# A change to a kernel

A Trainium2 kernel in raw Bass. Each change is traced through the code before it is run; then its result is given, and at the end why.

## The inputs

From the reference program:

~~~python
kernel_name = 'mk_gnn_preln_d1_gnn_r8_1ac952'
~~~

The reference program's inputs, by name, type and shape:

~~~text
x: float32 [6250, 128]
src: int32 [206250]
dst: int32 [206250]
edge_attr_50: float32 [206250, 50]
L0_gnn_fw1: float32 [50, 128]
L0_gnn_fb1: float32 [128]
L0_gnn_fw2: float32 [128, 128]
L0_gnn_fb2: float32 [128]
L0_gnn_aw1: float32 [128, 128]
L0_gnn_ab1: float32 [128]
L0_gnn_aw2: float32 [128, 128]
L0_gnn_ab2: float32 [128]
L0_gnn_ow1: float32 [128, 128]
L0_gnn_ob1: float32 [128]
L0_gnn_ow2: float32 [128, 128]
L0_gnn_ob2: float32 [128]
~~~

## The kernel

This version passes the check below. Parts that the changes do not touch are left out, as marked.

~~~python
import numpy as np
import concourse.bass as bass
from concourse import mybir
from contextlib import ExitStack
P = 128
F = 128
NG = 50
N_NODES = 6250
N_EDGES = 206250
NODE_TILES = -(-N_NODES // P)
CH = 7
N_CHUNKS = NODE_TILES // CH
CHC = CH * P
STAT_PARTS = ((0, 3), (3, N_CHUNKS))
TPG = 4
GC = TPG * P
L = 2 * TPG
PAIR_EDGES = L * P
PAIRS = -(-N_EDGES // PAIR_EDGES)
EDGE_TILES = PAIRS * L
XG = 5
SETS = 4
# ... lines 23 to 59 stand in the diff
    return c + (1 + AHEAD - d)
def gnn_layer(nc, x, src_t, dst_t, attr_t, fw1, fb1, fw2, fb2, aw1, ab1, aw2, ab2, ow1, ob1, ow2, ob2, out):
    f32, i32, bf16 = mybir.dt.float32, mybir.dt.int32, mybir.dt.bfloat16
    ALU, ACT, AX = mybir.AluOpType, mybir.ActivationFunctionType, mybir.AxisListType
    table = nc.dram_tensor("node_table", [NODE_TILES * P, F], f32).ap()
    def node_rows(t, first, n):
        return t[first * P:(first + n) * P, :].rearrange("(p t) f -> p t f", t=n)
    with ExitStack() as ctx:
        def sb(name, shape, dt=f32):
            return ctx.enter_context(nc.sbuf_tensor(name, shape, dt))
        def sem(name):
            return ctx.enter_context(nc.semaphore(name))
# ... lines 72 to 78 left out
        cols = sb("cols", [P, 3])
        rows = sb("rows", [P, 3, F])
        fb2_part = sb("fb2_part", [P, 3, F], bf16)
        fb2_rest = sb("fb2_rest", [P, 2, F])
        fb2_rows = sb("fb2_rows", [P, TPG, F], bf16)
        xs = sb("xs", [P, NODE_TILES, F])
# ... lines 85 to 91 stand in the diff
        src = sb("src", [P, EDGE_TILES], i32)
        other = sb("other", [P, EDGE_TILES])
        base_i = sb("base_i", [1, PAIRS], i32)
# ... lines 95 to 99 left out
        attr = sb("attr", [P, 2 * PART * GC])
        xg = sb("xg", [P, XG, L, F])
        hid = sb("hid", [P, 4, GC])
        msg = sb("msg", [P, 2, 2, L, F])
        sums = sb("sums", [P, SETS, 2, F])
# ... lines 105 to 111 stand in the diff
        same, same_last = (spare[:, EDGE_TILES + i * (EDGE_TILES // 2):EDGE_TILES + (i + 1) * (EDGE_TILES // 2)].bitcast(bf16)
                           for i in range(2))
        low, high, least, fit = (spare[:, 2 * EDGE_TILES + i * PAIRS:2 * EDGE_TILES + (i + 1) * PAIRS] for i in range(4))
# ... lines 115 to 117 left out
        r_dst = r_all[:, 0:EDGE_TILES]
        r_dst_i = msg[:, 1, :, :, :].rearrange("p b j f -> p (b j f)").bitcast(i32)[:, 0:EDGE_TILES]
        r_msg_s = msg[:, 0, 0, 0, :]
# ... lines 121 to 132 stand in the diff
            sem(n) for n in ("s_pool", "s_set", "s_base", "s_rel", "s_cover", "s_left"))
# ... lines 134 to 140 stand in the diff
        e_gathered = [sem(f"e_gathered{r}") for r in range(EARLY_PAIRS)]
# ... lines 142 to 151 stand in the diff
        a_l1, a_mid, a_l2, a_res, a_out = (sem(n) for n in ("a_l1", "a_mid", "a_l2", "a_res", "a_out"))
        def edges_left(eng):
            eng.wait_ge(s_left, 1)
            return eng.value_load(n_left[0:1, 0:1], min_val=0, max_val=(EDGE_TILES + PAIRS) * P)
# ... lines 156 to 162 stand in the diff
            sp.dma_start(dst_i, dst_t).then_inc(s_dst, 16)
            for name, a in (("fw2_s", fw2), ("ow1_s", ow1), ("ow2_s", ow2)):
# ... lines 165 to 191 stand in the diff
                sp.dma_start(r_dst_i, dst_t).then_inc(r_din, 16)
                with sp.Fori(0, PAIRS) as q:
                    with sp.Fori(0, 2) as half:
                        with sp.Fori(0, TPG) as j:
                            t = q * L + half * TPG + j
                            sp.wait_ge(r_msg, t + 1)
                            sp.sem_inc(r_taken, 1)
# ... lines 199 to 204 left out
        def _(pool):
            pool.memset(ident[:, :], 0.0).then_inc(s_pool, 1)
            pool.iota(iota[:, :], pattern=[[1, RW]], base=0, channel_multiplier=0,
                      allow_small_or_imprecise_dtypes=True).then_inc(s_pool, 1)
            pool.wait_ge(s_pool, 2)
# ... lines 210 to 230 stand in the diff
                    pool.wait_ge(r_in, t * 32 + 32)
                    pool.wait_ge(r_msg, t + 1)
                    pool.sem_inc(r_taken, 1)
                    pool.indirect_dma_start(r_x, None, table[:, :],
                                            bass.IndirectOffsetOnAxis(ap=r_src[:, 0:1], axis=0)).then_inc(r_gat, 16)
        @block.scalar
        def _(act):
            for name, a in (("aw1_s", aw1), ("aw2_s", aw2)):
                act.dma_start(w[name][:, :], a).then_inc(s_node_wts, 16)
            for i, b in enumerate((fb2, ab2, ob2)):
# ... lines 241 to 249 stand in the diff
                m = moments[:, 2, STAT_PARTS[k][0] * CH:STAT_PARTS[k][1] * CH]
                act.activation(m, m, ACT.Sqrt).then_inc(s_std, 1)
            def relu_ln(c, b):
                act.wait_ge(s_tr, run(c, 2))
                act.wait_ge(s_hx, run(c, 2))
                for j in range(CH):
                    t = c * CH + j
# ... lines 257 to 266 stand in the diff
            act.wait_ge(s_rstd, 1)
            relu_ln(0, 0)
# ... lines 269 to 272 left out
            act.wait_ge(s_rstd, 2)
# ... lines 274 to 278 left out
            act.activation(e_moments[:, 2, :], e_moments[:, 2, :], ACT.Sqrt).then_inc(s_std, 1)
            def silu_hid(q):
                for h in range(2):
                    g = 2 * q + h
                    act.wait_ge(hid_sum, run(q))
                    act.wait_ge(fil_done, run(g, 4))
                    act.activation(hid[:, g % 4, :], hid_ps[h], ACT.Silu, bias=cols[:, 0:1]).then_inc(hid_done, 1)
            def mask(tiles, b, signal):
                for j in range(L):
# ... lines 288 to 340 stand in the diff
                def link(i):
                    step[0] += 1
                    i.then_inc(s_step, 1)
                    dve.wait_ge(s_step, step[0])
# ... lines 345 to 350 left out
                dve.tensor_scalar(m[:, 2, :], m[:, 2, :], 1.0 / F, EPS, ALU.mult, ALU.add).then_inc(s_var, 1)
            def scales_of(m, n_std):
# ... lines 353 to 355 left out
                dve.wait_ge(s_step, step[0])
                dve.scalar_tensor_tensor(out=m[:, 3, :], in0=m[:, 0, :], scalar=-0.5, in1=m[:, 2, :],
                                         op0=ALU.mult, op1=ALU.mult).then_inc(s_rstd, 1)
            def transposed(c):
                dve.wait_ge(s_tr, run(c))
                dve.wait_ge(s_l1, run(c, 1))
                dve.tensor_copy(hT[:, :], tr_ps[:, 0:CHC]).then_inc(s_hT, 1)
            def add_h(c, b):
                dve.wait_ge(s_h, run(c))
                xc = xs[:, c * CH:(c + 1) * CH, :]
                dve.tensor_tensor(xc, xc, hs[:, b, :, :], ALU.add).then_inc(s_hx, 1)
# ... lines 367 to 373 left out
            for k, (first, last) in enumerate(STAT_PARTS):
                for c in range(first, last):
                    dve.wait_ge(s_x[c], 16 * len(chunk_outs(c)))
# ... lines 377 to 382 left out
                dve.wait_ge(s_step, step[0])
                part = moments[:, :, first * CH:last * CH]
                moments_of(stats[:, first * CH:last * CH, :], part)
                scales_of(part, k + 1)
# ... lines 387 to 393 stand in the diff
            for c in range(N_CHUNKS):
                if c + 1 < N_CHUNKS:
# ... lines 396 to 406 left out
            dve.memset(agg[:, :], 0.0).then_inc(s_set, 1)
# ... lines 408 to 448 left out
            dve.tensor_scalar(n_left[:, :], left_ps, -1.0, float((EDGE_TILES + PAIRS) * P), ALU.mult,
                              ALU.add).then_inc(s_left, 1)
            for t in range(EARLY_PAIRS * L):
                if t % L == 0:
                    dve.wait_ge(e_gathered[t // L], 16 * L)
# ... lines 454 to 456 left out
            dve.wait_ge(s_step, step[0])
            moments_of(stats[:, 0:EARLY_PAIRS * L, :], e_moments)
            scales_of(e_moments, 3)
            dve.wait_ge(s_hx, run(N_CHUNKS - 1))
# ... lines 461 to 463 left out
            dve.wait_ge(s_tab, 16 * (AHEAD + table_writes(N_CHUNKS - 1)))
            def one_hot_first(b, q, signal):
                dve.tensor_tensor(onehot[:, b, 0, :], iota[:, 0:WIN],
                                  ends[:, 0, q:q + 1].to_broadcast([P, WIN]), ALU.is_equal).then_inc(signal, 1)
            def one_hot_last(b, q, signal):
                dve.scalar_tensor_tensor(out=onehot[:, b, 1, :], in0=iota[:, 0:WIN], scalar=ends[:, 1, q:q + 1],
# ... lines 470 to 545 stand in the diff
                dve.wait_ge(r_din, 16)
                dve.tensor_copy(r_dst, r_dst_i).then_inc(r_key, 1)
                dve.wait_ge(r_key, 2)
                with dve.Fori(0, EDGE_TILES) as t:
                    dve.wait_ge(r_gat, t * 16 + 16)
                    dve.wait_ge(r_fil, t + 1)
                    dve.wait_ge(r_win, t * R_WINDOWS + 1)
                    dve.tensor_tensor(r_msg_s, fil_ps[0][:, 0:P], r_x, ALU.mult).then_inc(r_msg, 1)
                    for k in range(R_WINDOWS):
                        dve.wait_ge(r_win, t * R_WINDOWS + (k + 1))
# ... lines 556 to 575 stand in the diff
                    i = pe.matmul(l1_ps[:, a:b], weights, source(a, b), start=True, stop=True)
                i.then_inc(summed, 1)
            def layer2(to, n_tiles, weights, summed):
# ... lines 579 to 593 stand in the diff
                layer1(lambda a, b: hT[:, a:b], CH, w["aw1_s"][:, :], s_l1)
            def node_layer2(c):
# ... lines 596 to 604 stand in the diff
            for c in range(N_CHUNKS):
                node_layer1(c)
# ... lines 607 to 611 left out
            pe.matmul(misc_ps[:, 0:PAIRS], ones[0:1, :], first_dst[:, :], start=True, stop=True).then_inc(s_base, 1)
            pe.wait_ge(s_res, run(N_CHUNKS - 1))
# ... lines 614 to 616 left out
            pe.matmul(left_ps, ones[:, :], n_all[:, :], start=True, stop=True).then_inc(s_cover, 1)
            pe.wait_ge(s_left, 1)
            def hidden_of(to, features, signal):
                for half in range(2):
                    at = slice(HALF * half, HALF * half + NG)
                    i = pe.matmul(to[half], fw1_s[at, :], features[at, :], start=True, stop=True)
                i.then_inc(signal, 1)
            def filters_of(to, b, signal):
                for j in range(TPG):
                    pe.matmul(to[:, j * P:(j + 1) * P], hid[:, b, j * P:(j + 1) * P], w["fw2_s"][:, :],
                              start=(j == 0), stop=False)
                pe.matmul(to, ones_b[:, :], fb2_rows[:, :, :].rearrange("p j f -> p (j f)"), start=False,
# ... lines 629 to 635 stand in the diff
                    pe.wait_ge(attr_in[q // PART % 2], (q // PART // 2 + 1) * 32)
# ... lines 637 to 701 stand in the diff
                    pe.wait_ge(r_in, t * 32 + 32)
                    pe.matmul(r_hid_ps, fw1_s[0:NG, :], attr[0:NG, 0:P], start=True, stop=True)\
# ... lines 704 to 706 left out
                    pe.matmul(fil_ps[0][:, 0:P], hid[:, 0, 0:P], w["fw2_s"][:, :], start=True, stop=False)
                    pe.matmul(fil_ps[0][:, 0:P], ones_b[:, :], fb2_rows[:, 0, :], start=False, stop=True)\
# ... lines 709 to 722 stand in the diff
    from concourse.bass_utils import run_bass_kernel_spmd
    pad = EDGE_TILES * P - N_EDGES
    src_p = np.concatenate([np.asarray(src), np.zeros(pad, np.asarray(src).dtype)])
    dst_p = np.concatenate([np.asarray(dst), np.full(pad, N_NODES, np.asarray(dst).dtype)])
    features = np.zeros((EDGE_TILES * P, NG), np.asarray(edge_attr_50).dtype)
    features[:N_EDGES] = np.asarray(edge_attr_50)
    xp = np.zeros((NODE_TILES * P, F), np.asarray(x).dtype)
# ... lines 730 to 738 stand in the diff
    nc = bacc.Bacc("TRN2", target_bir_lowering=False, num_devices=1)
    args = [nc.dram_tensor("in_" + n, a.shape, mybir.dt.from_np(a.dtype), kind="ExternalInput").ap()
# ... lines 741 to 745 left out
~~~

## The check

Each version is built for the chip and then run in the instruction-level simulator with its race detector on. The run must end, and the outputs must be finite and agree with the reference within bounds. A version can fail by a data race, a semaphore race, a deadlock, NaN or inf, wrong values, a read of memory that it has not written, or a refusal by the build. The simulator fills memory that was never written with NaN and refuses most reads of bytes that still belong to an earlier tile. The race detector takes semaphore waits and drains, with what follows from them, as order. Queue order serves between TensorE's matmuls and transposes, except in the row-tile case below; on another engine it does not order a compute instruction's write after an earlier compute instruction's read, whatever the distance. It also counts as data races, when nothing orders them, two engines on one PSUM bank and 32-partition quadrant, reads included; two matmuls from different row tiles of one tiling mode into one bank and quadrant; and two Pool instructions in which different Q7 cores both read or both write the same 16 partitions, the cores being counted from each operand's start partition. A wait on an engine's compute instruction covers its earlier compute instructions. Most reads of SBUF or PSUM bytes last written under another tensor's name are refused, padding included.

## Change 1, to the kernel above

~~~diff
--- before.py
+++ after.py
@@ -23,37 +23,61 @@
 PART = 4
 EARLY_PAIRS = 6
 MAIN_PAIRS = PAIRS - EARLY_PAIRS
-MAIN_TILES = MAIN_PAIRS * L
-ATTR_PARTS = MAIN_PAIRS // PART
 WIN = 64
 AGG = N_NODES + WIN
 R_WINDOWS = 14
 RW = AGG // R_WINDOWS
 EPS = 1e-5
-assert NODE_TILES == N_CHUNKS * CH and MAIN_PAIRS == ATTR_PARTS * PART and AGG == R_WINDOWS * RW
-OUTS = ((32, 0, 7), (64, 7, 7), (96, 14, 7), (128, 21, 7), (160, 28, 7), (160, 35, 2), (180, 37, 5), (188, 42, 3),
-        (196, 45, 4))
-RUNS = ((0, 32), (32, 64), (64, 96), (96, 128), (128, 160), (160, 180), (180, 188), (188, 196))
-assert OUTS[-1] == (MAIN_PAIRS, NODE_TILES - OUTS[-1][2], OUTS[-1][2])
-CHECKPOINTS = [(at, (first + n) * P) for i, (at, first, n) in enumerate(OUTS[:-1]) if OUTS[i + 1][0] != at]
+assert NODE_TILES == N_CHUNKS * CH and AGG == R_WINDOWS * RW
+EARLY_TURNS = (40, 72, 104, 136, 168, 184)
+MAIN_TURNS = [s for s in range(PAIRS) if s not in EARLY_TURNS]
+PARTS_OF = [0] * PAIRS
+for i, s in enumerate(MAIN_TURNS):
+    PARTS_OF[s] = i
+for i, s in enumerate(EARLY_TURNS):
+    PARTS_OF[s] = MAIN_PAIRS + i
+MAIN_OF = {s: i for i, s in enumerate(MAIN_TURNS)}
+EARLY_OF = {s: i for i, s in enumerate(EARLY_TURNS)}
+GROUPS = tuple((c * CH + a, n) for c in range(N_CHUNKS) for a, n in (((0, 4), (4, 3)) if c < N_CHUNKS - 1 else ((0, 3), (3, 4))))
+def turns_for(first, n):
+    parts = min(MAIN_PAIRS, ((first + n) * P * N_EDGES // N_NODES + 3 * PAIR_EDGES // 2) // PAIR_EDGES + 1)
+    return MAIN_TURNS[parts - 1] + 1 if parts < MAIN_PAIRS else PAIRS
+OUTS = [(first, n, turns_for(first, n)) for first, n in GROUPS]
+assert OUTS[-1][2] == PAIRS and OUTS[-2][2] < PAIRS - 4
+EARLY_STEPS = dict(relu=0, transposed=1, copied=2, first=3, middle=4, second=5, rows=6)
+OUT_STEPS = dict(first=0, middle=1, second=2, rows=3, stored=4)
+def tasks():
+    done, free, outs, halves = [], 0, list(range(len(OUTS) - 1)), list(range(2 * EARLY_PAIRS))
+    for s in range(PAIRS):
+        if s < free:
+            continue
+        if outs and OUTS[outs[0]][2] + 3 <= s:
+            done.append(("out", outs.pop(0), s))
+            free = s + OUT_STEPS["rows"] + 1
+        elif halves and not (outs and OUTS[outs[0]][2] + 3 <= s + 6):
+            done.append(("early", halves.pop(0), s))
+            free = s + EARLY_STEPS["rows"] + 1
+    assert not outs and not halves
+    return done
+TASKS = tasks()
+TASK_OF = {(kind, n): b for b, (kind, n, _) in enumerate(TASKS)}
+STEPS = {}
+for b, (kind, n, at) in enumerate(TASKS):
+    for step, d in (EARLY_STEPS if kind == "early" else OUT_STEPS).items():
+        STEPS.setdefault(at + d, []).append((kind, step, b, n))
+assert max(STEPS) < PAIRS
+assert all(TASKS[TASK_OF["early", 2 * r + 1]][2] + EARLY_STEPS["rows"] < s for r, s in enumerate(EARLY_TURNS))
+CHECKPOINTS = [(turns, (first + n) * P) for first, n, turns in OUTS[:-1]]
+assert all(a < b for (a, _), (b, _) in zip(CHECKPOINTS, CHECKPOINTS[1:]))
 def chunk_outs(c):
-    return [(first, n) for _, first, n in OUTS if c * CH <= first < (c + 1) * CH]
-assert all(sum(n for _, n in chunk_outs(c)) == CH for c in range(N_CHUNKS))
+    return [(first, n) for first, n in GROUPS if c * CH <= first < (c + 1) * CH]
 def table_writes(c):
     return sum(len(chunk_outs(i)) for i in range(c + 1))
-def main_part(pair, early, output):
-    early(0, N_CHUNKS)
-    mlp, r, k = N_CHUNKS + 2, 1, 0
-    for first, end in RUNS:
-        for q in range(first, end):
-            pair(q, q - first, q == end - 1)
-        if r < EARLY_PAIRS:
-            early(r, mlp)
-            mlp, r = mlp + 2, r + 1
-        for at, tile, n in OUTS:
-            if at == end:
-                output(tile, n, k, end, r, mlp)
-                mlp, k = mlp + 1, k + 1
+def turns(pair, task):
+    for s in range(PAIRS):
+        pair(s)
+        for kind, step, b, n in STEPS.get(s, ()):
+            task(kind, step, b, n)
 AHEAD = 4
 HALF = 64
 def run(c, d=0):
@@ -85,7 +109,7 @@
         hs = sb("hs", [P, 2, CH, F])
         hT = sb("hT", [P, CHC])
         mid = sb("mid", [P, CHC])
-        res = sb("res", [P, CH, F])
+        res = sb("res", [P, 2 * TPG, F])
         stats = sb("stats", [P, NODE_TILES, 6])
         moments = sb("moments", [P, 4, NODE_TILES])
         agg = sb("agg", [P, AGG])
@@ -105,7 +129,6 @@
         onehot = sb("onehot", [P, SETS, 2, WIN])
         e_x = sb("e_x", [P, EARLY_PAIRS * L, F])
         e_moments = sb("e_moments", [P, 4, EARLY_PAIRS * L])
-        e_attr = sb("e_attr", [P, GC])
         warm = sb("warm", [P, 1])
         spare = msg[:, :, :, :, :].rearrange("p a b j f -> p (a b j f)")
         dst_i = spare[:, 0:EDGE_TILES].bitcast(i32)
@@ -121,12 +144,12 @@
         r_onehot = msg[:, 0, 1, :, :].rearrange("p j f -> p (j f)")[:, 0:RW]
         banks = [ctx.enter_context(nc.psum_tensor(f"banks{i}", [P, 1024], f32)) for i in range(4)]
         bank = [banks[i // 2][:, 512 * (i % 2):512 * (i % 2) + 512] for i in range(8)]
-        hid_ps, fil_ps, sum_ps = bank[0:2], bank[2:6], bank[6:8]
+        hid_ps, fil_ps, node_ps = bank[0:2], bank[2:6], bank[7]
+        sum_ps = [bank[6][:, i * WIN:(i + 1) * WIN] for i in range(SETS)]
         l1_ps, tr_ps, l2_ps, misc_ps = banks
-        left_ps = sum_ps[1][:, 0:1]
+        left_ps = bank[7][:, 0:1]
         r_hid_ps = bank[0][:, 0:P]
-        e_hid_ps, e_fil_ps = bank[0:2], bank[4]
-        e_l1_ps, e_tr_ps, e_l2_ps = bank[2], bank[3], bank[5]
+        r_sum_ps = bank[6][:, 0:RW]
         s_node_wts, s_wts, s_cols, s_rows, s_dst = (sem(n) for n in ("s_node_wts", "s_wts", "s_cols", "s_rows", "s_dst"))
         s_x = [sem(f"s_x{i}") for i in range(N_CHUNKS)]
         s_pool, s_set, s_base, s_rel, s_cover, s_left = (
@@ -134,7 +157,8 @@
         s_fb2, s_step, s_var, s_std, s_rstd = (sem(n) for n in ("s_fb2", "s_step", "s_var", "s_std", "s_rstd"))
         s_h, s_hx, s_tr, s_hT, s_l1, s_mid, s_l2, s_res = (
             sem(n) for n in ("s_h", "s_hx", "s_tr", "s_hT", "s_l1", "s_mid", "s_l2", "s_res"))
-        s_tab, s_out, s_xs = sem("s_tab"), sem("s_out"), sem("s_xs")
+        s_tab, s_xs = sem("s_tab"), sem("s_xs")
+        s_out = [sem("s_out_a"), sem("s_out_b")]
         src_in, e_src_in = sem("src_in"), sem("e_src_in")
         attr_in = [sem("attr_in_a"), sem("attr_in_b")]
         gathered = [[sem(f"gathered{s}{h}") for h in range(2)] for s in range(XG)]
@@ -142,10 +166,8 @@
         hid_sum, hid_done, fil_done, oh_zero, oh_done, msg_done, masked, tot_done, red_done, win_done, win_added = (
             sem(n) for n in ("hid_sum", "hid_done", "fil_done", "oh_zero", "oh_done", "msg_done", "masked", "tot_done",
                              "red_done", "win_done", "win_added"))
-        e_attr_in, e_hid_sum, e_hid_done, e_fil_done, e_oh_zero, e_oh_done, e_msg_done, e_masked, \
-            e_tot_done, e_red_done, e_win_done, e_added = (
-                sem(n) for n in ("e_attr_in", "e_hid_sum", "e_hid_done", "e_fil_done", "e_oh_zero", "e_oh_done",
-                                 "e_msg_done", "e_masked", "e_tot_done", "e_red_done", "e_win_done", "e_added"))
+        n_relu, n_tr, n_hT, n_l1, n_mid, n_l2, n_rows = (
+            sem(n) for n in ("n_relu", "n_tr", "n_hT", "n_l1", "n_mid", "n_l2", "n_rows"))
         r_din, r_key, r_in, r_gat, r_l1, r_hid, r_fil, r_msg, r_one, r_win, r_add, r_taken = (
             sem(n) for n in ("r_din", "r_key", "r_in", "r_gat", "r_l1", "r_hid", "r_fil", "r_msg", "r_one", "r_win",
                              "r_add", "r_taken"))
@@ -156,7 +178,8 @@
         block = ctx.enter_context(nc.Block())
         @block.sync
         def _(sp):
-            sp.dma_start(src[:, MAIN_TILES:EDGE_TILES], src_t[:, MAIN_TILES:EDGE_TILES]).then_inc(e_src_in, 16)
+            for r, s in enumerate(EARLY_TURNS):
+                sp.dma_start(src[:, s * L:(s + 1) * L], src_t[:, s * L:(s + 1) * L]).then_inc(e_src_in, 16)
             for c in range(N_CHUNKS):
                 for first, n in chunk_outs(c):
                     sp.dma_start(xs[:, first:first + n, :], node_rows(x, first, n)).then_inc(s_x[c], 16)
@@ -165,27 +188,24 @@
                 sp.dma_start(w[name][:, :], a).then_inc(s_wts, 16)
             for half in range(2):
                 sp.dma_start(fw1_s[HALF * half:HALF * half + NG, :], fw1).then_inc(s_wts, 16)
-            sp.dma_start(src[:, 0:MAIN_TILES], src_t[:, 0:MAIN_TILES]).then_inc(src_in, 16)
+            for a, b in zip((0,) + tuple(s + 1 for s in EARLY_TURNS), EARLY_TURNS + (PAIRS,)):
+                sp.dma_start(src[:, a * L:b * L], src_t[:, a * L:b * L]).then_inc(src_in, 16)
             sp.sem_inc(s_tab, 16 * AHEAD)
             for c in range(N_CHUNKS):
                 sp.wait_ge(s_res, run(c))
                 for first, n in chunk_outs(c):
                     sp.dma_start(node_rows(table, first, n), res[:, first - c * CH:first - c * CH + n, :]).then_inc(s_tab, 16)
-            def pair(q, s, last):
-                if q % PART == 0:
-                    if q >= 2 * PART:
-                        sp.wait_ge(hid_sum, run(q + PART - 1, 2 * PART))
-                    at = q % (2 * PART) * GC
+            def pair(s):
+                if s % PART == 0:
+                    n = min(PART, PAIRS - s)
+                    if s >= 2 * PART:
+                        sp.wait_ge(hid_sum, run(s - PART - 1))
+                    at = s % (2 * PART) * GC
                     for half in range(2):
-                        sp.dma_start(attr[HALF * half:HALF * half + NG, at:at + PART * GC],
-                                     attr_t[half, :, q * GC:(q + PART) * GC]).then_inc(attr_in[q // PART % 2], 16)
-            def early(r, mlp):
-                if r > 0:
-                    sp.wait_ge(e_hid_sum, r)
-                for half in range(2):
-                    sp.dma_start(e_attr[HALF * half:HALF * half + NG, :],
-                                 attr_t[half, :, (MAIN_PAIRS + r) * GC:(MAIN_PAIRS + r + 1) * GC]).then_inc(e_attr_in, 16)
-            main_part(pair, early, lambda *_: None)
+                        sp.dma_start(attr[HALF * half:HALF * half + NG, at:at + n * GC],
+                                     attr_t[half, :, s * GC:(s + n) * GC]).then_inc(attr_in[s // PART % 2], 16)
+            for s in range(PAIRS):
+                pair(s)
             n = edges_left(sp)
             with sp.If(n > 0):
                 sp.wait_ge(r_msg, 1)
@@ -210,21 +230,22 @@
             pool.affine_select(out=ident[:, :], in_=ident[:, :], compare_op=ALU.not_equal, fill=1.0, base=0,
                                pattern=[[-1, P]], channel_multiplier=1).then_inc(s_pool, 1)
             pool.wait_ge(s_pool, 3)
-            pool.wait_ge(e_src_in, 16)
-            for t in range(EARLY_PAIRS * L):
-                pool.indirect_dma_start(e_x[:, t, :], None, x[:, :],
-                                        bass.IndirectOffsetOnAxis(ap=src[:, MAIN_TILES + t:MAIN_TILES + t + 1], axis=0))\
-                    .then_inc(e_gathered[t // L], 16)
-            pool.wait_ge(src_in, 16)
+            pool.wait_ge(e_src_in, 16 * EARLY_PAIRS)
+            for r, s in enumerate(EARLY_TURNS):
+                for j in range(L):
+                    pool.indirect_dma_start(e_x[:, r * L + j, :], None, x[:, :],
+                                            bass.IndirectOffsetOnAxis(ap=src[:, s * L + j:s * L + j + 1], axis=0))\
+                        .then_inc(e_gathered[r], 16)
+            pool.wait_ge(src_in, 16 * (EARLY_PAIRS + 1))
             pool.wait_ge(s_tab, 16 * (AHEAD + table_writes(N_CHUNKS - 1)))
-            for q in range(MAIN_PAIRS):
+            for i, s in enumerate(MAIN_TURNS):
                 for h in range(2):
-                    if q >= XG:
-                        pool.wait_ge(msg_done, run(2 * (q - XG) + h))
+                    if i >= XG:
+                        pool.wait_ge(msg_done, run(2 * MAIN_TURNS[i - XG] + h))
                     for j in range(TPG * h, TPG * h + TPG):
-                        pool.indirect_dma_start(xg[:, q % XG, j, :], None, table[:, :],
-                                                bass.IndirectOffsetOnAxis(ap=src[:, q * L + j:q * L + j + 1], axis=0))\
-                            .then_inc(gathered[q % XG][h], 16)
+                        pool.indirect_dma_start(xg[:, i % XG, j, :], None, table[:, :],
+                                                bass.IndirectOffsetOnAxis(ap=src[:, s * L + j:s * L + j + 1], axis=0))\
+                            .then_inc(gathered[i % XG][h], 16)
             n = edges_left(pool)
             with pool.If(n > 0):
                 with pool.Fori(0, EDGE_TILES) as t:
@@ -241,9 +262,8 @@
                 act.dma_start(rows[:, i, :], b.rearrange("(o f) -> o f", o=1).to_broadcast([P, F])).then_inc(s_rows, 16)
             for i, b in enumerate((fb1, ab1, ob1)):
                 act.dma_start(cols[:, i:i + 1], b.rearrange("(f o) -> f o", o=1)).then_inc(s_cols, 16)
-            for ahead in (s_h, s_mid, a_mid, hid_done, masked, e_hid_done):
+            for ahead in (s_h, s_mid, a_mid, hid_done, masked):
                 act.sem_inc(ahead, AHEAD)
-            act.sem_inc(s_out, 16 * AHEAD)
             act.sem_inc(a_out, 16 * AHEAD)
             def deviations(k):
                 act.wait_ge(s_var, k + 1)
@@ -257,10 +277,10 @@
                     i = act.activation(hs[:, b, j, :], xs[:, t, :], ACT.Relu,
                                        bias=moments[:, 3, t:t + 1], scale=moments[:, 2, t:t + 1])
                 i.then_inc(s_h, 1)
-            def silu_mid(mlp, n, bias, summed=s_l1, used=s_l2, mid_done=s_mid, source=l1_ps):
+            def silu_mid(mlp, n, bias, summed=s_l1, used=s_l2, mid_done=s_mid):
                 act.wait_ge(summed, run(mlp))
                 act.wait_ge(used, run(mlp, 1))
-                act.activation(mid[:, 0:n], source[:, 0:n], ACT.Silu, bias=cols[:, bias:bias + 1]).then_inc(mid_done, 1)
+                act.activation(mid[:, 0:n], l1_ps[:, 0:n], ACT.Silu, bias=cols[:, bias:bias + 1]).then_inc(mid_done, 1)
             act.wait_ge(s_set, 1)
             act.activation(warm[:, :], ones[:, 0:1], ACT.Sqrt)
             deviations(0)
@@ -288,53 +308,56 @@
                     i = act.activation(msg[:, b, 1, j, :], msg[:, b, 0, j, :], ACT.Identity,
                                        scale=other[:, tiles + j:tiles + j + 1])
                 i.then_inc(signal, 1)
-            def pair(q, s, last):
+            def pair(s):
                 if s == 0:
-                    silu_hid(q)
-                if not last:
-                    silu_hid(q + 1)
-                act.wait_ge(msg_done, run(2 * q + 1))
-                act.wait_ge(red_done, run(q, 2))
-                mask(q * L, q % 2, masked)
-            def relu_early(e, h):
-                act.wait_ge(s_tr, run(e, 1) + N_CHUNKS)
-                for j in range(TPG):
-                    t = e * TPG + j
-                    i = act.activation(hs[:, h, j, :], e_x[:, t, :], ACT.Relu, bias=e_moments[:, 3, t:t + 1],
-                                       scale=e_moments[:, 2, t:t + 1])
-                i.then_inc(s_h, 1)
-            def early(r, mlp):
-                act.wait_ge(s_rstd, 3)
-                relu_early(2 * r, 0)
-                act.wait_ge(e_hid_sum, r + 2)
-                for h in range(2):
-                    act.activation(hid[:, h, :], e_hid_ps[h], ACT.Silu, bias=cols[:, 0:1]).then_inc(e_hid_done, 1)
-                relu_early(2 * r + 1, 1)
-                for h in range(2):
-                    silu_mid(mlp + h, GC, 1, source=e_l1_ps)
-                act.wait_ge(e_msg_done, run(2 * r + 1))
-                mask(r * L + MAIN_TILES, 0, e_masked)
-            def output(first, n, k, pairs, earlies, mlp):
-                silu_mid(mlp, n * P, 2)
-                act.wait_ge(s_res, run(mlp))
-                act.dma_start(node_rows(out, first, n), res[:, 0:n, :]).then_inc(s_out, 16)
+                    silu_hid(s)
+                if s + 1 < PAIRS:
+                    silu_hid(s + 1)
+                act.wait_ge(msg_done, run(2 * s + 1))
+                act.wait_ge(red_done, run(s, 2))
+                mask(s * L, s % 2, masked)
+            def task(kind, step, b, n):
+                if step == "relu":
+                    if n >= 2:
+                        act.wait_ge(n_tr, n - 1)
+                    for j in range(TPG):
+                        t = n * TPG + j
+                        i = act.activation(hs[:, n % 2, j, :], e_x[:, t, :], ACT.Relu, bias=e_moments[:, 3, t:t + 1],
+                                           scale=e_moments[:, 2, t:t + 1])
+                    i.then_inc(n_relu, 1)
+                elif step == "middle":
+                    width, bias = (GC, 1) if kind == "early" else (OUTS[n][1] * P, 2)
+                    act.wait_ge(n_l1, b + 1)
+                    if b > 0:
+                        act.wait_ge(n_l2, b)
+                    act.activation(mid[:, 0:width], node_ps[:, 0:width], ACT.Silu, bias=cols[:, bias:bias + 1])\
+                        .then_inc(n_mid, 1)
+                elif step == "stored":
+                    first, tiles, _ = OUTS[n]
+                    act.wait_ge(n_rows, b + 1)
+                    act.dma_start(node_rows(out, first, tiles), res[:, TPG * (n % 2):TPG * (n % 2) + tiles, :])\
+                        .then_inc(s_out[n % 2], 16)
             act.wait_ge(s_hx, run(N_CHUNKS - 1))
             act.wait_ge(s_left, 1)
-            main_part(pair, early, output)
-            act.wait_ge(s_out, 16 * run(len(OUTS) - 1))
+            act.wait_ge(s_rstd, 3)
+            turns(pair, task)
+            for step in ("middle", "stored"):
+                task("out", step, len(TASKS), len(OUTS) - 1)
+            for i in range(2):
+                act.wait_ge(s_out[i], 16 * len(OUTS[i::2]))
             n = edges_left(act)
             with act.If(n > 0):
                 with act.Fori(0, EDGE_TILES) as t:
                     act.wait_ge(r_l1, t + 1)
                     act.activation(hid[:, 0, 0:P], r_hid_ps, ACT.Silu, bias=cols[:, 0:1]).then_inc(r_hid, 1)
-                for k, (_, first, n) in enumerate(OUTS):
+                for k, (first, n, _) in enumerate(OUTS):
                     silu_mid(k, n * P, 2, a_l1, a_l2, a_mid)
                     act.wait_ge(a_res, run(k))
                     act.dma_start(node_rows(out, first, n), res[:, 0:n, :]).then_inc(a_out, 16)
                 act.wait_ge(a_out, 16 * run(len(OUTS) - 1))
         @block.vector
         def _(dve):
-            for ahead in (s_hT, s_hx, s_res, a_res, msg_done, red_done, win_added, e_msg_done):
+            for ahead in (s_hT, s_hx, s_res, a_res, msg_done, red_done, win_added):
                 dve.sem_inc(ahead, AHEAD)
             step = [0]
             def moments_of(st, m):
@@ -387,7 +410,7 @@
             def add_bias(c):
                 dve.wait_ge(s_l2, run(c))
                 dve.wait_ge(s_tab, 16 * (AHEAD + table_writes(c - 1)))
-                dve.tensor_tensor(res[:, :, :], l2_ps[:, 0:CHC].rearrange("p (t f) -> p t f", f=F),
+                dve.tensor_tensor(res[:, 0:CH, :], l2_ps[:, 0:CHC].rearrange("p (t f) -> p t f", f=F),
                                   rows[:, 1:2, :].to_broadcast([P, CH, F]), ALU.add).then_inc(s_res, 1)
             dve.wait_ge(s_rows, 48)
             add_h(0, 0)
@@ -470,76 +493,68 @@
                                          in1=onehot[:, b, 0, :], op0=ALU.is_equal, op1=ALU.subtract).then_inc(signal, 1)
             def row_sums(s, b, m, signal):
                 dve.reduce_sum(sums[:, s, m, :], msg[:, b, m, :, :].rearrange("p j f -> p f j"), AX.X).then_inc(signal, 1)
-            def add_window(q, b, signal):
-                base = dve.value_load(base_i[0:1, q:q + 1], min_val=0, max_val=N_NODES)
+            def add_main(s):
+                base = dve.value_load(base_i[0:1, s:s + 1], min_val=0, max_val=N_NODES)
                 window = agg[:, bass.ds(base, WIN)]
-                dve.tensor_tensor(window, window, sum_ps[b][:, 0:WIN], ALU.add).then_inc(signal, 1)
-            def add_main(q, b):
-                dve.wait_ge(win_done, run(q))
-                dve.wait_ge(win_added, run(q, 1))
-                add_window(q, b, win_added)
-            def other_sums(q):
-                dve.wait_ge(masked, run(q))
-                row_sums(q % SETS, q % 2, 1, red_done)
-            def pair(q, s, last):
+                dve.wait_ge(win_done, run(s))
+                dve.wait_ge(win_added, run(s, 1))
+                dve.tensor_tensor(window, window, sum_ps[s % SETS], ALU.add).then_inc(win_added, 1)
+            def other_sums(s):
+                dve.wait_ge(masked, run(s))
+                row_sums(s % SETS, s % 2, 1, red_done)
+            def pair(s):
                 if s >= 3:
-                    add_main(q - 3, (q - 3) % 2)
-                one_hot_first(q % SETS, q, oh_zero)
+                    add_main(s - 3)
+                one_hot_first(s % SETS, s, oh_zero)
                 for h in range(2):
                     tiles = slice(TPG * h, TPG * h + TPG)
-                    dve.wait_ge(gathered[q % XG][h], (q // XG + 1) * 16 * TPG)
-                    dve.wait_ge(fil_done, run(2 * q + h))
-                    dve.tensor_tensor(msg[:, q % 2, 0, tiles, :].rearrange("p j f -> p (j f)"), fil_ps[(2 * q + h) % 4],
-                                      xg[:, q % XG, tiles, :].rearrange("p j f -> p (j f)"), ALU.mult).then_inc(msg_done, 1)
+                    if s in EARLY_OF:
+                        r = EARLY_OF[s]
+                        rows_of = e_x[:, r * L + TPG * h:r * L + TPG * h + TPG, :]
+                        dve.wait_ge(n_rows, TASK_OF["early", 2 * r + h] + 1)
+                    else:
+                        i = MAIN_OF[s]
+                        rows_of = xg[:, i % XG, tiles, :]
+                        dve.wait_ge(gathered[i % XG][h], (i // XG + 1) * 16 * TPG)
+                    dve.wait_ge(fil_done, run(2 * s + h))
+                    dve.tensor_tensor(msg[:, s % 2, 0, tiles, :].rearrange("p j f -> p (j f)"), fil_ps[(2 * s + h) % 4],
+                                      rows_of.rearrange("p j f -> p (j f)"), ALU.mult).then_inc(msg_done, 1)
                     if h == 0:
-                        dve.wait_ge(oh_zero, q + 1)
-                        one_hot_last(q % SETS, q, oh_done)
-                dve.wait_ge(msg_done, run(2 * q + 1))
-                row_sums(q % SETS, q % 2, 0, tot_done)
+                        dve.wait_ge(oh_zero, s + 1)
+                        one_hot_last(s % SETS, s, oh_done)
+                dve.wait_ge(msg_done, run(2 * s + 1))
+                row_sums(s % SETS, s % 2, 0, tot_done)
                 if s > 0:
-                    other_sums(q - 1)
-                if last:
-                    other_sums(q)
-                    for d in range(2, -1, -1):
-                        add_main(q - d, (q - d) % 2)
-            def early(r, mlp):
-                one_hot_first(0, r + MAIN_PAIRS, e_oh_zero)
-                for h in range(2):
-                    e = 2 * r + h
-                    dve.wait_ge(s_tr, run(e) + N_CHUNKS)
-                    dve.wait_ge(s_l1, run(mlp + h, 1))
-                    dve.tensor_copy(hT[:, 0:GC], e_tr_ps).then_inc(s_hT, 1)
-                    if h == 0:
-                        dve.wait_ge(e_oh_zero, r + 1)
-                        one_hot_last(0, r + MAIN_PAIRS, e_oh_done)
-                    e_rows = e_x[:, r * L + h * TPG:r * L + (h + 1) * TPG, :]
-                    dve.wait_ge(s_l2, run(mlp + h))
-                    dve.tensor_tensor(e_rows, e_l2_ps.rearrange("p (j f) -> p j f", f=F),
-                                      rows[:, 1:2, :].to_broadcast([P, TPG, F]), ALU.add).then_inc(s_res, 1)
-                    dve.wait_ge(s_res, run(mlp + h))
-                    dve.wait_ge(e_fil_done, run(e))
-                    dve.tensor_tensor(msg[:, 0, 0, TPG * h:TPG * h + TPG, :],
-                                      e_fil_ps.rearrange("p (j f) -> p j f", f=F), e_rows, ALU.mult).then_inc(e_msg_done, 1)
-                dve.wait_ge(e_msg_done, run(2 * r + 1))
-                row_sums(0, 0, 0, e_tot_done)
-                dve.wait_ge(e_masked, r + 1)
-                row_sums(0, 0, 1, e_red_done)
-                dve.wait_ge(e_win_done, r + 1)
-                add_window(r + MAIN_PAIRS, 0, e_added)
-                dve.wait_ge(e_added, r + 1)
-            def output(first, n, k, pairs, earlies, mlp):
-                xc = xs[:, first:first + n, :]
-                dve.tensor_tensor(xc, xc, rows[:, 2:3, :].to_broadcast([P, n, F]), ALU.add).then_inc(s_xs, 1)
-                dve.wait_ge(s_l2, run(mlp))
-                dve.wait_ge(s_out, run(k, 1) * 16)
-                dve.wait_ge(s_xs, k + 1)
-                dve.tensor_tensor(res[:, 0:n, :], l2_ps[:, 0:n * P].rearrange("p (t f) -> p t f", f=F), xc,
-                                  ALU.add).then_inc(s_res, 1)
-            main_part(pair, early, output)
+                    other_sums(s - 1)
+            def task(kind, step, b, n):
+                if step == "copied":
+                    dve.wait_ge(n_tr, n + 1)
+                    dve.tensor_copy(hT[:, 0:GC], node_ps).then_inc(n_hT, 1)
+                elif step == "rows" and kind == "early":
+                    dve.wait_ge(n_l2, b + 1)
+                    dve.tensor_tensor(e_x[:, n * TPG:(n + 1) * TPG, :], node_ps.rearrange("p (j f) -> p j f", f=F),
+                                      rows[:, 1:2, :].to_broadcast([P, TPG, F]), ALU.add).then_inc(n_rows, 1)
+                elif step == "rows":
+                    first, tiles, _ = OUTS[n]
+                    xc = xs[:, first:first + tiles, :]
+                    dve.tensor_tensor(xc, xc, rows[:, 2:3, :].to_broadcast([P, tiles, F]), ALU.add).then_inc(s_xs, 1)
+                    dve.wait_ge(n_l2, b + 1)
+                    if n >= 2:
+                        dve.wait_ge(s_out[n % 2], n // 2 * 16)
+                    dve.wait_ge(s_xs, n + 1)
+                    dve.tensor_tensor(res[:, TPG * (n % 2):TPG * (n % 2) + tiles, :],
+                                      node_ps[:, 0:tiles * P].rearrange("p (t f) -> p t f", f=F), xc, ALU.add)\
+                        .then_inc(n_rows, 1)
+            turns(pair, task)
+            other_sums(PAIRS - 1)
+            for s in range(PAIRS - 3, PAIRS):
+                add_main(s)
+            task("out", "rows", len(TASKS), len(OUTS) - 1)
             n = edges_left(dve)
             with dve.If(n > 0):
-                dve.wait_ge(win_added, run(MAIN_PAIRS - 1))
-                dve.wait_ge(s_out, 16 * run(len(OUTS) - 1))
+                dve.wait_ge(win_added, run(PAIRS - 1))
+                for i in range(2):
+                    dve.wait_ge(s_out[i], 16 * len(OUTS[i::2]))
                 dve.sem_inc(r_msg, 1)
                 dve.sem_inc(r_win, 1)
                 dve.memset(agg[:, :], 0.0).then_inc(r_key, 1)
@@ -556,20 +571,20 @@
                         dve.tensor_scalar(r_onehot, iota[:, :], float(k * RW), r_dst[:, bass.ds(t, 1)],
                                           ALU.add, ALU.is_equal).then_inc(r_one, 1)
                         dve.wait_ge(r_win, t * R_WINDOWS + (k + 2))
-                        dve.tensor_tensor(agg[:, k * RW:(k + 1) * RW], agg[:, k * RW:(k + 1) * RW], sum_ps[0][:, 0:RW],
+                        dve.tensor_tensor(agg[:, k * RW:(k + 1) * RW], agg[:, k * RW:(k + 1) * RW], r_sum_ps,
                                           ALU.add).then_inc(r_add, 1)
                         dve.wait_ge(r_add, t * R_WINDOWS + (k + 1))
-                for k, (_, first, n) in enumerate(OUTS):
+                for k, (first, n, _) in enumerate(OUTS):
                     dve.wait_ge(a_l2, run(k))
                     dve.wait_ge(a_out, run(k, 1) * 16)
                     dve.tensor_tensor(res[:, 0:n, :], l2_ps[:, 0:n * P].rearrange("p (t f) -> p t f", f=F),
                                       xs[:, first:first + n, :], ALU.add).then_inc(a_res, 1)
         @block.tensor
         def _(pe):
-            def transposes(to, b, n_tiles):
+            def transposes(to, b, n_tiles, signal):
                 for j in range(n_tiles):
                     i = pe.transpose(to[:, j * P:(j + 1) * P], hs[:, b, j, :], ident[:, :])
-                i.then_inc(s_tr, 1)
+                i.then_inc(signal, 1)
             def layer1(source, n_tiles, weights, summed):
                 for a in range(0, n_tiles * P, GC):
                     b = min(a + GC, n_tiles * P)
@@ -579,15 +594,15 @@
                 for j in range(n_tiles):
                     i = pe.matmul(to[:, j * P:(j + 1) * P], mid[:, j * P:(j + 1) * P], weights, start=True, stop=True)
                 i.then_inc(summed, 1)
-            def out_layer2(n_tiles, summed):
+            def out_layer2(to, n_tiles, summed):
                 nodes = mid[:, 0:n_tiles * P].rearrange("f (p t) -> f t p", t=n_tiles)
                 for t in range(n_tiles):
-                    i = pe.matmul(l2_ps[:, t * P:(t + 1) * P], nodes[:, t, :], w["ow2_s"][:, :], start=True, stop=True)
+                    i = pe.matmul(to[:, t * P:(t + 1) * P], nodes[:, t, :], w["ow2_s"][:, :], start=True, stop=True)
                 i.then_inc(summed, 1)
             def node_transposes(c, b):
                 pe.wait_ge(s_h, run(c))
                 pe.wait_ge(s_hT, run(c, 1))
-                transposes(tr_ps, b, CH)
+                transposes(tr_ps, b, CH, s_tr)
             def node_layer1(c):
                 pe.wait_ge(s_hT, run(c))
                 pe.wait_ge(s_mid, run(c, 1))
@@ -596,9 +611,8 @@
                 pe.wait_ge(s_mid, run(c))
                 pe.wait_ge(s_res, run(c, 1))
                 layer2(l2_ps, CH, w["aw2_s"][:, :], s_l2)
-            for ahead in (s_tr, s_l1, s_l2, a_l1, a_l2, hid_sum, fil_done, win_done, e_fil_done):
+            for ahead in (s_tr, s_l1, s_l2, a_l1, a_l2, hid_sum, fil_done, win_done):
                 pe.sem_inc(ahead, AHEAD)
-            pe.sem_inc(e_hid_sum, 1)
             pe.wait_ge(s_pool, 3)
             pe.wait_ge(s_node_wts, 32)
             node_transposes(0, 0)
@@ -629,7 +643,7 @@
                           stop=True).then_inc(signal, 1)
             def window_of(s, b, signal):
                 for m in range(2):
-                    i = pe.matmul(sum_ps[b][:, 0:WIN], sums[:, s, m, :], onehot[:, s, m, :], start=(m == 0), stop=(m == 1))
+                    i = pe.matmul(sum_ps[b], sums[:, s, m, :], onehot[:, s, m, :], start=(m == 0), stop=(m == 1))
                 i.then_inc(signal, 1)
             def hidden(q):
                 if q % PART == 0:
@@ -637,65 +651,48 @@
                 pe.wait_ge(hid_done, run(2 * q + 1, 2))
                 at = q % (2 * PART) * GC
                 hidden_of(hid_ps, attr[:, at:at + GC], hid_sum)
-            def window(q):
-                pe.wait_ge(win_added, run(q, 2))
-                pe.wait_ge(red_done, run(q))
-                window_of(q % SETS, q % 2, win_done)
-            def pair(q, s, last):
+            def window(s):
+                pe.wait_ge(win_added, run(s, SETS))
+                pe.wait_ge(red_done, run(s))
+                window_of(s % SETS, s % SETS, win_done)
+            def pair(s):
                 if s == 0:
-                    hidden(q)
-                if not last:
-                    hidden(q + 1)
+                    hidden(s)
+                if s + 1 < PAIRS:
+                    hidden(s + 1)
                 for h in range(2):
-                    g = 2 * q + h
+                    g = 2 * s + h
                     pe.wait_ge(msg_done, run(g, 4))
                     pe.wait_ge(hid_done, run(g))
                     filters_of(fil_ps[g % 4], g % 4, fil_done)
                 if s >= 2:
-                    window(q - 2)
-                if last:
-                    window(q - 1)
-                    window(q)
-            def early(r, mlp):
-                def transposed(h):
-                    e = 2 * r + h
-                    pe.wait_ge(s_h, run(e) + N_CHUNKS)
-                    pe.wait_ge(s_hT, run(e, 1) + N_CHUNKS)
-                    transposes(e_tr_ps, h, TPG)
-                def first_layer(h):
-                    pe.wait_ge(s_hT, run(2 * r + h) + N_CHUNKS)
-                    pe.wait_ge(s_mid, run(mlp + h, 1))
-                    pe.matmul(e_l1_ps, w["aw1_s"][:, :], hT[:, 0:GC], start=True, stop=True).then_inc(s_l1, 1)
-                pe.wait_ge(e_attr_in, r * 32 + 32)
-                hidden_of(e_hid_ps, e_attr, e_hid_sum)
-                transposed(0)
-                first_layer(0)
-                for h in range(2):
-                    e = 2 * r + h
-                    pe.wait_ge(e_msg_done, run(e, 1))
-                    pe.wait_ge(e_hid_done, run(e))
-                    filters_of(e_fil_ps, h, e_fil_done)
-                    if h == 0:
-                        transposed(1)
-                    pe.wait_ge(s_mid, run(mlp + h))
-                    pe.wait_ge(s_res, run(mlp + h, 1))
-                    layer2(e_l2_ps, TPG, w["aw2_s"][:, :], s_l2)
-                    if h == 0:
-                        first_layer(1)
-                pe.wait_ge(e_oh_done, r + 1)
-                pe.wait_ge(e_red_done, r + 1)
-                window_of(0, 0, e_win_done)
-                pe.wait_ge(e_added, r + 1)
-            def output(first, n, k, pairs, earlies, mlp):
-                pe.wait_ge(win_added, pairs + AHEAD)
-                pe.wait_ge(e_added, earlies)
-                pe.wait_ge(s_mid, run(mlp, 1))
-                layer1(lambda a, b: agg[:, first * P + a:first * P + b], n, w["ow1_s"][:, :], s_l1)
-                pe.wait_ge(s_mid, run(mlp))
-                pe.wait_ge(s_res, run(mlp, 1))
-                out_layer2(n, s_l2)
-                pe.wait_ge(s_res, run(mlp))
-            main_part(pair, early, output)
+                    window(s - 2)
+            def task(kind, step, b, n):
+                if step == "transposed":
+                    pe.wait_ge(n_relu, n + 1)
+                    if b > 0:
+                        pe.wait_ge(n_rows, b)
+                    transposes(node_ps, n % 2, TPG, n_tr)
+                elif step == "first" and kind == "early":
+                    pe.wait_ge(n_hT, n + 1)
+                    pe.matmul(node_ps, w["aw1_s"][:, :], hT[:, 0:GC], start=True, stop=True).then_inc(n_l1, 1)
+                elif step == "first":
+                    first, tiles, needed = OUTS[n]
+                    pe.wait_ge(win_added, run(needed - 1))
+                    pe.wait_ge(n_rows, b)
+                    pe.matmul(node_ps[:, 0:tiles * P], w["ow1_s"][:, :], agg[:, first * P:(first + tiles) * P], start=True,
+                              stop=True).then_inc(n_l1, 1)
+                elif step == "second":
+                    pe.wait_ge(n_mid, b + 1)
+                    if kind == "early":
+                        layer2(node_ps, TPG, w["aw2_s"][:, :], n_l2)
+                    else:
+                        out_layer2(node_ps, OUTS[n][1], n_l2)
+            turns(pair, task)
+            for s in range(PAIRS - 2, PAIRS):
+                window(s)
+            for step in ("first", "second"):
+                task("out", step, len(TASKS), len(OUTS) - 1)
             n = edges_left(pe)
             with pe.If(n > 0):
                 with pe.Fori(0, EDGE_TILES) as t:
@@ -709,14 +706,14 @@
                         .then_inc(r_fil, 1)
                     for k in range(R_WINDOWS):
                         pe.wait_ge(r_one, t * R_WINDOWS + (k + 1))
-                        pe.matmul(sum_ps[0][:, 0:RW], r_msg_s, r_onehot, start=True, stop=True).then_inc(r_win, 1)
+                        pe.matmul(r_sum_ps, r_msg_s, r_onehot, start=True, stop=True).then_inc(r_win, 1)
                 pe.wait_ge(r_add, EDGE_TILES * R_WINDOWS)
-                for k, (_, first, n) in enumerate(OUTS):
+                for k, (first, n, _) in enumerate(OUTS):
                     pe.wait_ge(a_mid, run(k, 1))
                     layer1(lambda a, b: agg[:, first * P + a:first * P + b], n, w["ow1_s"][:, :], a_l1)
                     pe.wait_ge(a_mid, run(k))
                     pe.wait_ge(a_res, run(k, 1))
-                    out_layer2(n, a_l2)
+                    out_layer2(l2_ps, n, a_l2)
 _W = ["fw1", "fb1", "fw2", "fb2", "aw1", "ab1", "aw2", "ab2", "ow1", "ob1", "ow2", "ob2"]
 def kernel(x, src, dst, edge_attr_50, **weights):
     import concourse.bacc as bacc
@@ -730,9 +727,9 @@
     xp[:N_NODES] = np.asarray(x)
     arrays = {
         "x": xp,
-        "src": np.ascontiguousarray(src_p.reshape(PAIRS, P, L).transpose(1, 0, 2).reshape(P, EDGE_TILES)),
-        "dst": np.ascontiguousarray(dst_p.reshape(PAIRS, P, L).transpose(1, 0, 2).reshape(P, EDGE_TILES)),
-        "attr": np.ascontiguousarray(features.reshape(PAIRS, P, 2, TPG, NG).transpose(2, 4, 0, 3, 1).reshape(2, NG, PAIRS * GC)),
+        "src": np.ascontiguousarray(src_p.reshape(PAIRS, P, L)[PARTS_OF].transpose(1, 0, 2).reshape(P, EDGE_TILES)),
+        "dst": np.ascontiguousarray(dst_p.reshape(PAIRS, P, L)[PARTS_OF].transpose(1, 0, 2).reshape(P, EDGE_TILES)),
+        "attr": np.ascontiguousarray(features.reshape(PAIRS, P, 2, TPG, NG)[PARTS_OF].transpose(2, 4, 0, 3, 1).reshape(2, NG, PAIRS * GC)),
     }
     for n in _W:
         arrays[n] = np.ascontiguousarray(np.asarray(weights["L0_gnn_" + n]))
~~~

### Trace

1. The hunks, in order.
- Constants and schedule: `EARLY_TURNS`, `MAIN_TURNS`, `PARTS_OF`, `OUTS`, `tasks()`, `STEPS`, `CHECKPOINTS`, `turns`. The early pairs now sit among 202 turns.
- Buffers: `res` grows from 7 to 8 tiles; `e_attr` goes.
- PSUM: `node_ps = bank[7]`; `sum_ps` becomes four 64-column windows, all of `bank[6]`; `left_ps` stays in bank 7; `r_sum_ps` is in bank 6.
- Semaphores: `s_out` becomes two; `n_relu` to `n_rows` are new; the `e_*` chain goes.
- Sync: split `src` loads, one `attr` stream. Pool: gathers by turn.
- Scalar, Vector, Tensor: `pair(s)` and `task(...)` replace runs, `early` and `output`.
- Fallback and host: renamed operands, inputs permuted by `PARTS_OF`.

2. Sizes and schedule. `PAIRS` = ceil(206250/1024) = 202, `EDGE_TILES` = 1616, `MAIN_PAIRS` = 196. The entry (42, 3) of `OUTS` gives (45·128·33 + 1536)//1024 + 1 = 188 parts, `MAIN_TURNS[187]` = 193, so 194 turns, which is below 198. Its task starts at 197 and its `stored` step falls at 201, below 202. The entry (38, 4) needs 180 turns, starts at 183 and frees at 187, so nothing blocks 197. The first output needs 19 turns and starts at 22. Twelve early halves of seven turns each fit between outputs well before 184, and halves 0 and 1 end by turn 13, before turn 40. No assert is seen to fail.

3. `src` and the gathers. Six early loads raise `e_src_in` to 96 and Pool waits `16 * EARLY_PAIRS` = 96. Seven other loads raise `src_in` to 112 and Pool waits 16·7. Both are full counts, as the Trainium skill's DMA page requires. The slot `xg[:, i % XG]` is reused after `msg_done` of `MAIN_TURNS[i - XG]`. This closes.

4. `attr`. At s = 8, Sync waits `hid_sum` for `run(3)`, so pairs 0 to 3 have been read before the first half is overwritten. At s = 200, n = 2 and the columns start at 200 % 8 = 0, with 1024 columns. `attr_in[0]` is awaited at (50//2 + 1)·32 = 832, which is 26 loads of 32. This closes.

5. Do the new node tasks cross in bank 7? `transposed` waits `n_rows` ≥ b, Vector's copy waits `n_tr`, `first` waits `n_hT`, Scalar's `middle` waits `n_l1`, `second` waits `n_mid`, and `rows` waits `n_l2`. Each access to `node_ps` hands over to the next. For outputs, `pe.wait_ge(n_rows, b)` stands before `first`. The width of 512 fp32 is exactly one bank. `hT` is rewritten after `n_tr`, which covers the earlier `first` on the same engine; `mid` is rewritten after `n_l2` ≥ b. This closes.

6. `e_x` and `res`. Early rows are written back into `e_x` after `n_l2`, which follows that half's ReLU through `n_relu`. The message waits `TASK_OF["early", 2 * r + h] + 1`. Output n uses half n % 2 of `res` and waits `s_out[n % 2]` at `n // 2 * 16`, all earlier DMAs on that semaphore. This closes.

7. Bank 6. Before, `sum_ps` was `bank[6:8]` indexed by q % 2, with `pe.wait_ge(win_added, run(q, 2))`. Now `sum_ps[s % SETS]` is a 64-column slice of one bank, and the wait is `pe.wait_ge(win_added, run(s, SETS))`. Does anything keep the matmuls of one window from the read of another?
`run(s, 4)` = s + 1. The semaphore begins at 4, so this asks only for the adds up to pair s - 4. At s = 1 the threshold is 2, already met by the head start.

8. The other waits, on the first trips. Tensor issues `window(0)` in turn 2 and `window(1)` in turn 3. Vector's turn 3 begins with `add_main(0)`, reading `sum_ps[0]` after `dve.wait_ge(win_done, run(0))`. `window(1)` waits `red_done` at `run(1)`, which is `other_sums(1)`, issued at the end of Vector's turn 2, hence before `add_main(0)`. That wait therefore covers nothing of `add_main(0)`.
Could the filters before `window(1)` order it? In turn 3, g = 6 and 7 wait `msg_done` `run(g, 4)`, the messages 2 and 3 of pair 1, made in Vector's turn 1. They also wait `hid_done` of pair 3, which Scalar makes in turn 2 from `fil_done` and `hid_sum`; its earlier masks wait only on messages and on `red_done` two pairs back. `hidden(4)` waits `hid_done` of pair 3. None of these follows `add_main(0)`.

9. The opposite direction. Does `add_main(0)` follow `window(1)`? It waits `win_done` ≥ `run(0)` = 5, reached by `window(0)` alone, and `win_added` ≥ 4. `value_load` adds no wait on Tensor. So the matmuls of `window(1)` write columns 64 to 127 of bank 6 while the Vector add may read columns 0 to 63 of the same bank in all four quadrants.
A middle turn agrees: in turn 50, `add_main(47)` waits only for window 47, while `window(48)` waits for the adds up to 44 and for `red_done` of 48, which covers Vector only through `add_main(46)`. At the end, `window(201)` needs adds up to 197 by `win_added` and up to 199 by `red_done`, against `add_main(200)`. Tasks change the spacing on some turns, not on turn 3: its `("early", 0, 0)` steps are `first`, and the Tensor work for it comes after `pair(3)`.

10. Do disjoint columns rescue this? The Trainium skill's PSUM page says a Tensor write and a Vector read of one bank and quadrant collide even at different columns, so guarding must be by bank and quadrant. The check counts that pair as a data race. The accumulation itself is sound: each window's two matmuls are adjacent on the Tensor queue, so one window's clearing of written-bits never splits another's group. The fault is the collision alone.

11. The rest, briefly. `r_sum_ps` is 451 columns wide and fits a bank. `sums` and `onehot` sets rotate by four; when `one_hot_first(s)` rewrites a set, `add_main(s - 3)` has only shown window s - 3 done, and that wait covers window s - 4 on the same engine. The checkpoint code in lines 408 to 448 is left out and is not judged.

12. Weighing. The slots, counts and the bank 7 chain close. The four windows in bank 6 leave Tensor writes and Vector reads unordered from turn 3 on, in nearly every turn, whatever the data. No circular wait or build refusal was found ahead of it. The forecast is a data race by PSUM bank conflict.

Verdict before the run: it fails with a data race (chance of passing: 6 in 100).

### Result

The version failed with a data race.

~~~text
PsumBankConflict: PSUM bank conflict (core 0): PE WRITE(banks3) and the earlier DVE READ(banks3) both use PSUM bank 6, partitions 0-31, and nothing orders them: the earlier instruction is DVE instruction #206 and engine PE is only synchronized with DVE instructions through #204.
Prior Instruction I-9542 : DVE TensorTensor out=[dt.float32@agg_set:R[DVE_tmp_9545][[6314, 128], [1, 64]]] in=[dt.float32@agg_set:R[DVE_tmp_9545][[6314, 128], [1, 64]], dt.float32@banks3_set:[[1024, 128], [1, 64]]] op=AluOpType.add  update:S[win_added]++1
Current Instruction I-15914 :  PE Matmult wait:S[red_done]>=6 out=[dt.float32@banks3_set+64:[[1024, 128], [1, 64]]] in=[dt.float32@onehot_set+128:[[512, 128], [1, 64]], dt.float32@sums_set+256:[[1024, 128], [1, 128]]] start_tensor_calc=True stop_tensor_calc=False tile_size=(128, 128) tile_position=(0, 0) 
~~~

## Trying a fix

Steps 8 and 9 found it: the Tensor write at `banks3_set+64` with `red_done` >= 6 is `window(1)`, and DVE #206 is `add_main(0)`, outside the cover through #204. This repair makes each window wait for the previous pair's add.

~~~diff
--- before.py
+++ after.py
@@ -653,5 +653,5 @@
                 hidden_of(hid_ps, attr[:, at:at + GC], hid_sum)
             def window(s):
-                pe.wait_ge(win_added, run(s, SETS))
+                pe.wait_ge(win_added, run(s, 1))
                 pe.wait_ge(red_done, run(s))
                 window_of(s % SETS, s % SETS, win_done)
~~~

`run(s, 1)` is s + 4, so window s follows the adds through pair s - 1, while add s already follows window s; bank 6 alternates strictly. No circle appears: in turn s Tensor waits for `add_main(s - 3)`, which opens Vector's turn and needs only the window of Tensor's previous turn. The tail alternates likewise. The main risk is a second fault, in the node tasks or in the checkpoint lines that are left out. Chance of passing: 85 in 100.

The patched version passed the check.

The pass confirms the one-line cure and shows no second fault behind it; the patched version was not run on a chip. Of the forecast, "needs only the window" is false: `add_main(s - 3)` also waits `win_added` for the preceding add. The order added is what one shared bank needs. Given up is the overlap of a window's matmuls with the preceding adds. The four slices stay; all eight banks are assigned, so a second window bank would cost another use.

## Why change 1 failed

The rule that decides is on the Trainium skill's PSUM page: two engines on one bank and quadrant collide, disjoint columns included. Before the change, the windows of neighbouring main pairs lay in two banks, and `run(q, 2)` made each main window wait for the add two pairs back, in its own bank. The hazard is real on a chip where the two accesses coincide: the page measures `PSUM_COLLISION` and wrong reads.

The trace in hindsight. Steps 8 to 10 decided it, and they hold on this pair.

Step 2 is false in "The entry (38, 4)": `GROUPS` gives chunk 5 the entries (35, 4) and (39, 3). The 180 turns and start 183 are right for (39, 3).

Step 9 is false in "up to 199 by `red_done`": Vector runs `add_main(198)` in turn 201, then, after the turns, `other_sums(201)`, and after that `add_main(199)`. The cover ends at 198, so the add of 199 is exposed as well as that of 200. Step 9 is also false in "waits only for window 47": `add_main(47)` also waits `win_added` for the add of 46, which does not order it against `window(48)`.

Step 11 left the checkpoint code, which is left out above, unjudged. The failing run ended at its first conflict; the pass of the patched version leaves the semaphore chain of the node tasks standing, still in `bank[7]`.

To carry over. When several accumulation windows are packed as column slices of one PSUM bank, check that every Tensor write is ordered against every other engine's read or write in the same bank and quadrant, not just in its own slice. A wait that matches the slice count guards the slice alone.
